# A change to a kernel

A Trainium2 kernel in raw Bass. Each change is traced through the code before it is run; then its result is given, and at the end why.

## The inputs

The reference program's inputs, by name, type and shape:

~~~text
x: float32 [16, 128, 256]
ctx_1024: float32 [16, 128, 128]
fside_BxSx2_0: float32 [16, 128, 2]
L0_xattn_Wq: float32 [256, 256]
L0_xattn_Wkv: float32 [128, 512]
L0_xattn_Wout: float32 [256, 256]
L0_xattn_bout: float32 [256]
L0_ffn_gate_w: float32 [32, 256]
L0_ffn_w_gate_up: float32 [32, 256, 352]
L0_ffn_w_down: float32 [32, 176, 256]
L0_ffn_ws_gate_up: float32 [256, 704]
L0_ffn_ws_down: float32 [352, 256]
~~~

## The kernel

This version passes the check below. Parts that the changes do not touch are left out, as marked.

~~~python
from contextlib import ExitStack
import numpy as np
import concourse.bass as bass
from concourse import mybir
ALU = mybir.AluOpType
ACT = mybir.ActivationFunctionType
AX = mybir.AxisListType
F32 = mybir.dt.float32
F16 = mybir.dt.float16
U32 = mybir.dt.uint32
P = 128
NB, D, DC = 16, 256, 128
NH, HD = 32, 8
QUADS, SLOT = NH // 4, 32
DK = D // P
MAXROW = 3 * HD
HALF = SLOT // 2
SCALE = float(1.0 / np.sqrt(np.float32(HD)))
EPS = 1e-5
TWO_PI = 6.283185
BIG = 12582912.0
NE, INNER, TOPK, CAP = 32, 176, 6, 48
GROUPS, TOPG = 8, 3
SHARED = 2 * INNER
ROUTE_SCALE = 16.0
WUP = 64.0
RESIDENT = 10
IH = INNER // 2
T = NB * P
NPAIR, LANE = NE // 2, 64
GANG = 4
USED = LANE + CAP
FIND = 8
HUGE, USED_UP = 3.0e38, -3.0e38
class Batch:
    def __init__(self, half, par):
        self.half, self.par = half + par // 2, par % 2
# ... lines 38 to 40 left out
def at_least(eng, sem, count):
    if not isinstance(count, int) or count > 0:
        eng.wait_ge(sem, count)
def build(nc, x, ctx_in, pos, wq, wkv, wout, bout, gate_w, w_gu, w_dn, ws_gu, ws_dn, out):
    with ExitStack() as es:
        def keep(name, shape, dt=F32):
            return es.enter_context(nc.sbuf_tensor(name, shape, dt))
        def sem(name):
            return es.enter_context(nc.semaphore(name))
        X = keep("X", [P, NB, D])
        identf = keep("identf", [P, P])
# ... lines 52 to 64 left out
        self.sem = sem
# ... lines 66 to 74 left out
    def load_first(self, eng, pair, part):
        if part < 2:
            eng.dma_start(self.first_gu[:, pair, part], self.pairs_gu[:, pair, part]).then_inc(self.first_in, 16)
        else:
            eng.dma_start(self.first_dn[:, pair], self.pairs_dn[:, pair]).then_inc(self.first_in, 16)
    def load(self, eng, pair):
        place = pair % len(self.gu)
        for e in range(2):
            eng.dma_start(self.gu[place][:, e], self.w_gu[:, 2 * pair + e]).then_inc(self.pair_in[place], 16)
        eng.dma_start(self.dn[place], self.w_dn[:, 2 * pair:2 * pair + 2]).then_inc(self.pair_in[place], 16)
# ... lines 85 to 89 left out
class Ahead:
# ... lines 91 to 98 left out
    def load(self, eng, part, raw):
        gate_w, ws_gu, ws_dn = self.sources
        if part < DK:
            eng.dma_start(raw[:, part, :], ws_gu[part * P:part * P + P]).then_inc(self.wsg_in, 16)
        if part == DK:
            eng.dma_start(self.WSD[:, 0:2, :], ws_dn[0:2 * P].rearrange("(c p) n -> p c n", p=P)).then_inc(self.w2_in, 16)
        if part == DK + 1:
            eng.dma_start(self.WSD[0:SHARED - 2 * P, 2, :], ws_dn[2 * P:SHARED]).then_inc(self.w2_in, 16)
            eng.dma_start(self.gw[:, :], gate_w).then_inc(self.gw_in, 16)
    def split_hi(self, act, raw):
        act.wait_ge(self.wsg_in, 16 * DK)
        act.activation(self.WSG[:, :, 0, :], raw[:, :, :], ACT.Copy, scale=WUP).then_inc(self.wsg_hi, 1)
    def split_lo(self, dve, raw):
        dve.wait_ge(self.wsg_hi, 1)
        dve.scalar_tensor_tensor(out=self.WSG[:, :, 1, :], in0=raw[:, :, :], scalar=WUP, in1=self.WSG[:, :, 0, :],
                                 op0=ALU.mult, op1=ALU.subtract).then_inc(self.wsg_lo, 1)
    PARTS = DK + 2
def attention(nc, sem, X, identf, st2, ring, ahead, x, ctx_in, pos, wq, wkv, wout, bout):
    with ExitStack() as es:
        def sb(name, shape, dt=F32):
            return es.enter_context(nc.sbuf_tensor(name, shape, dt))
        POS = sb("POS", [P, NB, 2])
        WQ = sb("WQ", [P, DK, D])
        WKV = sb("WKV", [P, 2 * D])
        WO = sb("WO", [P, DK, D])
        BO = sb("BO", [P, D])
        identh = sb("identh", [P, P], F16)
        CT = [sb(f"CT{i}", [P, DC]) for i in range(2)]
        xn = sb("xn", [P, D])
        xcT = [sb(f"xcT{i}", [P, 3, P]) for i in range(2)]
        t1 = sb("t1", [P, 2 * D])
        t2 = sb("t2", [P, 2 * D])
        rot = sb("rot", [P, 2 * D])
        tokst = [sb(f"tokst{i}", [P, 2, NH, SLOT], F16) for i in range(2)]
        qst = [sb(f"qst{i}", [P, QUADS, P], F16) for i in range(2)]
        kT = sb("kT", [P, QUADS, P], F16)
        kz = [sb(f"kz{i}", [P, 4, QUADS, P], F16) for i in range(2)]
        V = [sb(f"V{i}", [P, NH * SLOT + SLOT]) for i in range(2)]
# ... lines 137 to 140 left out
        OT = sb("OT", [P, 4, P])
        rec = sb("rec", [P, NH // 2, 2])
        attn = sb("attn", [P, D])
        attnT = sb("attnT", [P, DK, P])
        st1 = sb("st1", [P, NB, 6])
        mv1 = sb("mv1", [P, NB, 2])
        rs1 = sb("rs1", [P, NB, 1])
        nb1 = sb("nb1", [P, NB, 1])
        ang = sb("ang", [P, 2, NB, 2, 2])
        turns = sb("turns", [P, 2, NB, 2, 2])
        raw_wsg = sb("raw_wsg", [P, DK, 2 * SHARED])
        RC = sb("RC", [P, NB, 4, 2])
        RS = sb("RS", [P, NB, 4, 2])
        bank = [es.enter_context(nc.psum_tensor(f"bank{i}", [P, 512], F32)) for i in range(8)]
        SB, STB, OB, M0, M1 = bank[0:2], bank[2:4], bank[4:6], bank[6], bank[7]
        x_in = [sem(f"x_in{i}") for i in range(4)]
        pos_in, w_in, bo_in = sem("pos_in"), sem("w_in"), sem("bo_in")
        ctx_in_s = [sem(f"ctx_in{i}") for i in range(2)]
        consts, consts2, kz_zero = sem("consts"), sem("consts2"), sem("kz_zero")
        mx_zero = sem("mx_zero")
        stat1, mv1_ok, std1, rs1_ok = sem("stat1"), sem("mv1_ok"), sem("std1"), sem("rs1_ok")
        turn_s, sin_s, rope_tab = sem("turn_s"), sem("sin_s"), sem("rope_tab")
        xn_ok, x_biased = sem("xn_ok"), sem("x_biased")
        xcT_mm, xcT_ok = sem("xcT_mm"), sem("xcT_ok")
        qk_mm, rope_ok, tokst_ok = sem("qk_mm"), sem("rope_ok"), sem("tokst_ok")
        rot_ok, hi_ok = ([sem(f"{n}_{w}") for w in "qk"] for n in ("rot_ok", "hi_ok"))
        qstT_mm, kstT_mm, qst_ok, kT_ok = sem("qstT_mm"), sem("kstT_mm"), sem("qst_ok"), sem("kT_ok")
        kz_in = [sem(f"kz_in{i}") for i in range(2)]
# ... lines 169 to 172 left out
        ob_mm, rec_ok, attn_ok = sem("ob_mm"), sem("rec_ok"), sem("attn_ok")
        attnT_mm, attnT_ok, wo_mm, x1_ok, st2_ok = (sem(n) for n in ("attnT_mm", "attnT_ok", "wo_mm", "x1_ok", "st2_ok"))
        xr = x.rearrange("b p d -> p b d")
        def periods(eng, period):
            for n in range(-3, 2):
                period(Batch(n // 2, n % 2))
            with eng.Fori(0, 5) as i:
                for u in range(2):
                    period(Batch(i, 2 + u))
            for n in range(12, NB + 2):
                period(Batch(n // 2, n % 2))
        def inside(b, lo=0, hi=NB - 1):
            return not isinstance(b.n, int) or lo <= b.n <= hi
        def split(eng, m):
            at_least(eng, rope_ok, m.n + 1)
            at_least(eng, tokst_ok, 2 * m.n)
            for w in (1, 0):
                part = slice(w * D, w * D + D)
                eng.tensor_tensor(rot[:, part], t1[:, part], t2[:, part], ALU.add).then_inc(rot_ok[w], 1)
            for w in (1, 0):
                eng.wait_ge(consts2, 6)
                at_least(eng, rot_ok[w], m.n + 1)
                hi = tokst[m.par][:, w, :, 0:HD]
                r = rot[:, w * D:w * D + D].rearrange("p (h d) -> p h d", d=HD)
                eng.tensor_copy(hi, r).then_inc(hi_ok[w], 1)
                eng.wait_ge(consts2, 6)
                at_least(eng, hi_ok[w], m.n + 1)
                a = (2 - w) * HD
                eng.tensor_tensor(tokst[m.par][:, w, :, a:a + HD], r, hi, ALU.subtract)
                a = (1 + w) * HD
                eng.tensor_copy(tokst[m.par][:, w, :, a:a + HD], hi).then_inc(tokst_ok, 1)
        block = es.enter_context(nc.Block())
        @block.sync
        def _(sp):
            sp.dma_start(POS[:, :, :], pos.rearrange("b p a -> p b a")).then_inc(pos_in, 16)
            for c in range(4):
                sp.dma_start(X[:, 4 * c:4 * c + 4, :], xr[:, 4 * c:4 * c + 4, :]).then_inc(x_in[c], 16)
                if c == 0:
                    sp.dma_start(CT[0][:, :], ctx_in[0]).then_inc(ctx_in_s[0], 16)
                    sp.dma_start(WQ[:, :, :], wq.rearrange("(c p) n -> p c n", p=P)).then_inc(w_in, 16)
                    sp.dma_start(WKV[:, :], wkv).then_inc(w_in, 16)
                    sp.dma_start(WO[:, :, :], wout.rearrange("(c p) n -> p c n", p=P)).then_inc(w_in, 16)
                    sp.dma_start(BO[:, :], bout.rearrange("(a n) -> a n", a=1).broadcast_to([P, D])).then_inc(bo_in, 16)
            def period(b):
                m1, m4 = b + 1, b + 4
                if inside(m1):
                    if isinstance(b.n, int) and b.n < 1:
                        sp.wait_ge(kz_zero, 2)
                        sp.wait_ge(kT_ok, m1.n + 1)
                    else:
                        sp.wait_ge(exp_ok, QUADS * b.n)
                    for j in range(4):
                        sp.dma_start(kz[m1.par][32 * j:32 * j + 32, j, :, :],
                                     kT[32 * j:32 * j + 32, :, :]).then_inc(kz_in[m1.par], 16)
                for g in (1, 3, 5, 7):
                    who, half = (b, (g + 3) // 2) if g < 5 else (m1, (g - 5) // 2)
                    if inside(who):
                        k = 4 * who.n + half
                        sp.wait_ge(mxs_ok, k + 1)
                        sp.dma_start(qst[who.par][MAXROW:P:SLOT, 2 * half:2 * half + 2, :],
                                     mxs[half % 2][:, :]).then_inc(mr_in[half % 2], 16)
                    if g == 1 and inside(m4):
                        at_least(sp, xcT_mm, m4.n - 1)
                        sp.wait_ge(consts, 2)
                        sp.dma_start(CT[m4.par][:, :], ctx_in[m4.n]).then_inc(ctx_in_s[m4.par], 16)
            periods(sp, period)
        @block.gpsimd
        def _(pool):
            pool.memset(identf[:, :], 0.0).then_inc(consts, 1)
            pool.memset(identh[:, :], 0.0).then_inc(consts, 1)
            pool.wait_ge(consts, 2)
            for m in (identf, identh):
                pool.affine_select(out=m[:, :], in_=m[:, :], compare_op=ALU.not_equal, fill=1.0, base=0,
                                   pattern=[[-1, P]], channel_multiplier=1).then_inc(consts2, 1)
            for i in range(2):
                pool.memset(tokst[i][:, :, :, MAXROW:SLOT], 0.0).then_inc(consts2, 1)
            pool.wait_ge(consts2, 4)
            for i in range(2):
                pool.memset(tokst[i][:, 1, :, MAXROW:MAXROW + 1], 1.0).then_inc(consts2, 1)
            for i in range(2):
                pool.memset(V[i][:, :], 0.0).then_inc(consts, 1)
            pool.wait_ge(consts, 4)
            for i in range(2):
                pool.memset(Vh[i][:, :, :, HD], 1.0).then_inc(consts, 1)
            pool.memset(ahead.zero[:, :], 0.0).then_inc(ahead.zero_ok, 1)
            def add_bias(m):
                at_least(pool, xn_ok, m.n + 1)
                pool.tensor_tensor(X[:, m.n, :], X[:, m.n, :], BO[:, :], ALU.add).then_inc(x_biased, 1)
            pool.wait_ge(bo_in, 16)
            def period(b):
                if inside(b + 3):
                    add_bias(b + 3)
                    if isinstance(b.n, int) and b.n == -3:
                        for i in range(2):
                            pool.memset(kz[i][:, :, :, :].rearrange("p j q t -> p (j q t)").bitcast(F32), 0.0).then_inc(kz_zero, 1)
                    if not (isinstance(b.n, int) and b.n == -3):
                        split(pool, b + 3)
            periods(pool, period)
        @block.scalar
        def _(act):
            act.wait_ge(turn_s, 5)
            act.activation(ang[:, :, :, :, :], turns[:, :, :, :, :], ACT.Sin, scale=TWO_PI).then_inc(sin_s, 1)
            def std(a, e, k):
                act.wait_ge(mv1_ok, 2 * k + 2)
                act.activation(rs1[:, a:e, 0], nb1[:, a:e, 0], ACT.Sqrt).then_inc(std1, 1)
            std(0, 4, 0)
            def norm(m):
                act.wait_ge(rs1_ok, 2 if isinstance(m.n, int) and m.n < 4 else 4)
                at_least(act, xcT_mm, m.n)
                act.activation(xn[:, :], X[:, m.n, :], ACT.Identity, bias=nb1[:, m.n, :],
                               scale=rs1[:, m.n, :]).then_inc(xn_ok, 1)
            def evac_xcT(m):
                at_least(act, xcT_mm, m.n + 1)
                at_least(act, v_mm, m.n - 1)
                act.copy(xcT[m.par][:, :, :], M1[:, 0:3 * P].rearrange("p (c t) -> p c t", c=3)).then_inc(xcT_ok, 1)
            norm(Batch(0, 0))
            def period(b):
                m1, m2, m3, m4, o = b + 1, b + 2, b + 3, b + 4, b + -1
                for g in range(QUADS):
                    if g == 6 and inside(o):
                        act.wait_ge(attnT_mm, o.n + 1)
                        at_least(act, wo_mm, o.n)
                        act.copy(attnT[:, :, :], OB[o.par][:, D:2 * D].rearrange("p (c t) -> p c t", c=DK)).then_inc(attnT_ok, 1)
                    if inside(b):
                        act.wait_ge(st_mm, QUADS * b.n + g + 1)
                        at_least(act, pv_mm, QUADS * b.n + g - 3)
                        act.activation(pw[g % 4][:, :], STB[g % 2][:, :], ACT.Exp, scale=SCALE).then_inc(exp_ok, 1)
                    if g == 0 and inside(m1):
                        at_least(act, v_mm, m1.n + 1)
                        act.wait_ge(consts, 6)
                        at_least(act, pv_mm, QUADS * b.n)
                        act.copy(Vh[m1.par][:, :, :, 0:HD], M0[:, 0:D].rearrange("p (f h d) -> p f h d", f=2, d=HD)).then_inc(v_ok, 1)
                    if g == 0 and inside(m3):
                        evac_xcT(m3)
                    if g == 1 and inside(o):
                        evac_OT(o)
                    if g == 1 and inside(m1):
                            at_least(act, qstT_mm, m1.n + 1)
                            at_least(act, st_mm, QUADS * b.n)
                            act.copy(qst[m1.par][:, :, :], M0[:, :].bitcast(F16).rearrange("p (q t) -> p q t", q=QUADS)).then_inc(qst_ok, 1)
                    if g == 4 and inside(m4):
                        norm(m4)
                    if g == 4 and isinstance(b.n, int) and b.n == -1:
                        std(4, NB, 1)
                    if g in (1, 4, 6) and not isinstance(b.n, int):
                        ring.load_first(act, b.n - 2, (1, 4, 6).index(g))
                    if g in (3, 6) and isinstance(b.n, int) and 12 <= b.n < 12 + ahead.PARTS // 2:
                        ahead.load(act, 2 * (b.n - 12) + g // 6, raw_wsg)
                    if g == 7 and isinstance(b.n, int) and b.n == 14:
                        ahead.split_hi(act, raw_wsg)
                    if g == 6 and inside(m2):
                        at_least(act, kstT_mm, m2.n + 1)
                        if inside(m1):
                            act.wait_ge(kz_in[m1.par], 64 * (m1.half + 1))
                        act.copy(kT[:, :, :], M0[:, :].bitcast(F16).rearrange("p (q t) -> p q t", q=QUADS)).then_inc(kT_ok, 1)
            def evac_OT(m):
                act.wait_ge(pv_mm, QUADS * m.n + QUADS)
                at_least(act, ob_mm, m.n)
                act.copy(OT[:, :, :], OB[m.par][:, :].rearrange("p (q t) -> p q t", q=4)).then_inc(OT_ok, 1)
            periods(act, period)
        @block.vector
        def _(dve):
            freq = [float(np.float32(10000.0) ** np.float32(-f / 2)) for f in range(2)]
            dve.wait_ge(pos_in, 16)
            for f in range(2):
                for c in range(2):
                    dve.tensor_scalar(turns[:, c, :, :, f], POS[:, :, :], freq[f] / (2 * np.pi), 0.25 * c,
                                      ALU.mult, ALU.add).then_inc(turn_s, 1)
            for i in range(2):
                dve.memset(mx[i][:, :], 0.0).then_inc(mx_zero, 1)
            dve.wait_ge(turn_s, 4)
            dve.tensor_scalar(ang[:, :, :, :, :], turns[:, :, :, :, :], BIG, BIG, ALU.add, ALU.subtract).then_inc(rope_tab, 1)
            dve.wait_ge(rope_tab, 1)
            dve.tensor_tensor(turns[:, :, :, :, :], turns[:, :, :, :, :], ang[:, :, :, :, :], ALU.subtract).then_inc(turn_s, 1)
            def statistics(a, e, k):
                for j in range(a, e):
                    if j % 4 == 0:
                        dve.wait_ge(x_in[j // 4], 16)
                    dve.bn_stats(st1[:, j, :], X[:, j, :]).then_inc(stat1, 1)
                for j in range(a, e):
                    dve.wait_ge(stat1, j + 1)
                    ins = dve.bn_aggr(mv1[:, j, :], st1[:, j, :])
                ins.then_inc(mv1_ok, 1)
                dve.wait_ge(mv1_ok, 2 * k + 1)
                dve.tensor_scalar(nb1[:, a:e, 0], mv1[:, a:e, 1], EPS, None, ALU.add).then_inc(mv1_ok, 1)
                if k == 0:
                    dve.wait_ge(sin_s, 1)
                    sin = ang[:, 0].rearrange("p b a f -> p b (a f)")
                    cos = ang[:, 1].rearrange("p b a f -> p b (a f)")
                    for r in range(2):
                        dve.tensor_copy(RC[:, :, :, r], cos)
                        dve.tensor_scalar(RS[:, :, :, r], sin, -1.0 if r == 0 else 1.0, None, ALU.mult).then_inc(rope_tab, 1)
                dve.wait_ge(std1, k + 1)
                dve.reciprocal(rs1[:, a:e, 0], rs1[:, a:e, 0]).then_inc(rs1_ok, 1)
                dve.wait_ge(rs1_ok, 2 * k + 1)
                dve.scalar_tensor_tensor(out=nb1[:, a:e, 0], in0=mv1[:, a:e, 0], scalar=-1.0, in1=rs1[:, a:e, 0],
                                         op0=ALU.mult, op1=ALU.mult).then_inc(rs1_ok, 1)
            statistics(0, 4, 0)
            dve.wait_ge(mx_zero, 2)
            dve.wait_ge(rope_tab, 3)
            def rope_cos(m):
                at_least(dve, qk_mm, m.n + 1)
                at_least(dve, rot_ok[0], m.n)
                o1 = t1[:, :].rearrange("p (x a) -> p x a", a=8)
                rc = RC[:, m.n].rearrange("p a r -> p (a r)").unsqueeze(1).broadcast_to([P, 2 * NH, 8])
                dve.tensor_tensor(o1, M1[:, :].rearrange("p (x a) -> p x a", a=8), rc, ALU.mult)
            def rope_sin(m):
                qk = M1[:, :].rearrange("p (x a r) -> p x a r", a=4, r=2)
                o2 = t2[:, :].rearrange("p (x a r) -> p x a r", a=4, r=2)
                for r in range(2):
                    rs = RS[:, m.n, :, r].unsqueeze(1).broadcast_to([P, 2 * NH, 4])
                    ins = dve.tensor_tensor(o2[:, :, :, r], qk[:, :, :, 1 - r], rs, ALU.mult)
                ins.then_inc(rope_ok, 1)
            def row_max(m, u):
                dve.wait_ge(s_mm, QUADS * m.n + u + 1)
                if not (isinstance(m.n, int) and 4 * m.n + u // 2 < 2):
                    dve.wait_ge(mxT_mm, 4 * m.n + u // 2 - 1)
                dve.tensor_reduce(mx[u // 2 % 2][:, u % 2:8:2], SB[u % 2][:, :].rearrange("p (j t) -> p j t", j=4),
                                  axis=AX.X, op=ALU.max, negate=True).then_inc(max_ok, 1)
            def evac_max(m, half):
                k = 4 * m.n + half
                dve.wait_ge(mxT_mm, k + 1)
                at_least(dve, mr_in[half % 2], 16 * (2 * m.n + half // 2))
                dve.tensor_copy(mxs[half % 2][:, :], SB[1][0:8, 0:P // 2].bitcast(F16)).then_inc(mxs_ok, 1)
            def normalise(m):
                at_least(dve, ob_mm, m.n + 1)
                ob = OB[m.par][:, :].rearrange("p (x f s) -> p x f s", f=2, s=HALF)
                at_least(dve, attn_ok, m.n)
                dve.reciprocal(rec[:, :, :], ob[:, :, :, HD]).then_inc(rec_ok, 1)
                at_least(dve, attnT_mm, m.n)
                dve.wait_ge(rec_ok, m.n + 1)
                dve.tensor_tensor(attn[:, :].rearrange("p (f x d) -> p x f d", f=2, d=HD), ob[:, :, :, 0:HD],
                                  rec[:, :, :].unsqueeze(3).broadcast_to([P, NH // 2, 2, HD]), ALU.mult).then_inc(attn_ok, 1)
            def add_out(m):
                dve.wait_ge(wo_mm, m.n + 1)
                dve.wait_ge(x_biased, m.n + 1)
                dve.tensor_tensor(X[:, m.n, :], OB[m.par][:, 0:D], X[:, m.n, :], ALU.add).then_inc(x1_ok, 1)
            def statistics2(m):
                dve.wait_ge(x1_ok, m.n + 1)
                dve.wait_ge(rope_tab, 3)
                dve.bn_stats(st2[:, m.n, :], X[:, m.n, :]).then_inc(st2_ok, 1)
            def period(b):
                m1, m3, o, o2 = b + 1, b + 3, b + -1, b + -2
                for g in range(QUADS):
                    if g % 2 == 1:
                        who, half = (b, (g + 3) // 2) if g < 5 else (m1, (g - 5) // 2)
                        if inside(who):
                            evac_max(who, half)
                    who, u = (b, g + 5) if g < 3 else (m1, g - 3)
                    if inside(who):
                        row_max(who, u)
                    if g == 0 and inside(o2):
                        add_out(o2)
                    if g == 1 and inside(o2):
                        statistics2(o2)
                    if g == 3 and inside(m3):
                        rope_cos(m3)
                    if g == 4 and inside(o):
                        normalise(o)
                    if g == 6 and inside(m3):
                        rope_sin(m3)
                    if g == 6 and isinstance(b.n, int) and b.n == -3:
                        split(dve, m3)
                    if g == 6 and isinstance(b.n, int) and b.n == -2:
                        statistics(4, NB, 1)
                    if g == 7 and isinstance(b.n, int) and b.n == 15:
                        ahead.split_lo(dve, raw_wsg)
            periods(dve, period)
        @block.tensor
        def _(pe):
            pe.wait_ge(consts2, 2)
            def transpose_xc(m):
                at_least(pe, xn_ok, m.n + 1)
                pe.wait_ge(ctx_in_s[m.par], 16 * (m.half + 1))
                at_least(pe, rope_ok, m.n)
                for c in range(DK):
                    pe.transpose(M1[:, c * P:c * P + P], xn[:, c * P:c * P + P], identf[:, :])
                pe.transpose(M1[:, DK * P:DK * P + P], CT[m.par][:, :], identf[:, :]).then_inc(xcT_mm, 1)
            def project_k(m):
                at_least(pe, xcT_ok, m.n + 1)
                pe.matmul(M1[:, D:2 * D], xcT[m.par][:, DK, :], WKV[:, 0:D], start=True, stop=True)
            def project_q(m):
                for c in range(DK):
                    ins = pe.matmul(M1[:, 0:D], xcT[m.par][:, c, :], WQ[:, c, :], start=(c == 0), stop=(c == DK - 1))
                ins.then_inc(qk_mm, 1)
            def transpose_q(m):
                at_least(pe, tokst_ok, 2 * m.n + 2)
                at_least(pe, v_ok, m.n + 1)
                for q in range(QUADS):
                    ins = pe.transpose(M0[:, q * 64:q * 64 + 64].bitcast(F16), tokst[m.par][:, 0, 4 * q:4 * q + 4, :], identh[:, :])
                ins.then_inc(qstT_mm, 1)
            def transpose_k(m):
                at_least(pe, tokst_ok, 2 * m.n + 1)
                at_least(pe, qst_ok, m.n)
                for q in range(QUADS):
                    ins = pe.transpose(M0[:, q * 64:q * 64 + 64].bitcast(F16), tokst[m.par][:, 1, 4 * q:4 * q + 4, :], identh[:, :])
                ins.then_inc(kstT_mm, 1)
            def project_v(m):
                at_least(pe, kT_ok, m.n + 1)
                pe.matmul(M0[:, 0:D], xcT[m.par][:, DK, :], WKV[:, D:2 * D], start=True, stop=True).then_inc(v_mm, 1)
            def logits_q(m, u):
                if u == 0:
                    at_least(pe, qst_ok, m.n + 1)
                    pe.wait_ge(kz_in[m.par], 64 * (m.half + 1))
                at_least(pe, max_ok, QUADS * m.n + u - 1)
                if u % 2:
                    at_least(pe, mxs_ok, 4 * m.n + u // 2)
                pe.matmul(SB[u % 2][:, :], qst[m.par][:, u, :], kz[m.par][:, :, u, :], start=True, stop=True).then_inc(s_mm, 1)
# ... lines 481 to 483 left out
            def logits_k(m, g):
# ... lines 485 to 491 left out
                ins.then_inc(st_mm, 1)
            def weigh_values(m, g):
                pe.wait_ge(exp_ok, QUADS * m.n + g + 1)
                if g == 0:
                    at_least(pe, v_ok, m.n + 1)
                    at_least(pe, x1_ok, m.n - 1)
                for j in range(4):
                    a = (4 * g + j) * SLOT
                    ins = pe.matmul(OB[m.par][32 * j:32 * j + 32, (g % 4) * P:(g % 4) * P + P], V[m.par][:, a:a + SLOT],
                                    pw[g % 4][:, j * P:j * P + P], start=(g == 0), stop=(g >= 4), tile_position=(0, 32 * j),
                                    skip_group_check=True)
                ins.then_inc(pv_mm, 1)
            def transpose_outputs(m):
                pe.wait_ge(OT_ok, m.n + 1)
                for q in range(4):
                    ins = pe.transpose(OB[m.par][:, q * P:q * P + P], OT[:, q, :], identf[:, :])
                ins.then_inc(ob_mm, 1)
            def transpose_attn(m):
                pe.wait_ge(attn_ok, m.n + 1)
                for c in range(DK):
                    ins = pe.transpose(OB[m.par][:, D + c * P:D + c * P + P], attn[:, c * P:c * P + P], identf[:, :])
                ins.then_inc(attnT_mm, 1)
            def project_out(m):
                pe.wait_ge(attnT_ok, m.n + 1)
                for c in range(DK):
                    ins = pe.matmul(OB[m.par][:, 0:D], attnT[:, c, :], WO[:, c, :], start=(c == 0), stop=(c == DK - 1))
                ins.then_inc(wo_mm, 1)
            pe.wait_ge(w_in, 48)
            def period(b):
                m1, m2, m3, o = b + 1, b + 2, b + 3, b + -1
                for g in range(QUADS):
                    if inside(b):
                        logits_k(b, g)
                    if g % 2 == 1:
                        who, half = (b, (g + 3) // 2) if g < 5 else (m1, (g - 5) // 2)
                        if inside(who):
                            transpose_max(who, half)
                    who, u = (b, g + 5) if g < 3 else (m1, g - 3)
                    if inside(who):
                        logits_q(who, u)
                    if g == 0 and inside(m1):
                        project_v(m1)
                    if g == 0 and inside(o):
                        for q in range(6, QUADS):
                            weigh_values(o, q)
                    if g in (4, 6) and inside(b):
                        for q in range(3 * g // 2 - 6, 3 * g // 2 - 3):
                            weigh_values(b, q)
                    if g == 0 and inside(m3):
                        transpose_xc(m3)
                    if g == 1 and inside(m1):
                        transpose_q(m1)
                    if g == 1 and inside(m3):
                        project_k(m3)
                    if g == 2 and inside(m3):
                        project_q(m3)
                    if g == 3 and inside(o):
                        transpose_outputs(o)
                    if g == 5 and inside(o):
                        transpose_attn(o)
                    if g == 5 and inside(m2):
                        transpose_k(m2)
                    if g == 7 and inside(o):
                        project_out(o)
            periods(pe, period)
def mixture(nc, sem, X, identf, st2, ring, ahead, out):
    G4, R = 4, CAP // 4
    FC = [(0, 128), (128, 128), (256, SHARED - 256)]
    SPLIT = [(c, a, b) for c in range(DK) for a, b in ((0, 0), (0, 1), (1, 0))]
    AHEAD = 3
    HB = 6
    H_STORED = [16 * len(range(i, NB // 2, HB // 2)) for i in range(HB // 2)]
    ROW = D + NE
    SAME = [sum(GANG - i for i in range(j)) * P for j in range(GANG + 1)]
    YW = 5
    with ExitStack() as es:
        def sb(name, shape, dt=F32):
            return es.enter_context(nc.sbuf_tensor(name, shape, dt))
        table = nc.dram_tensor("table", (T, ROW), F32, kind="Internal").ap()
        gw, WSG, WSD, zero, gw_in, w2_in = ahead.gw, ahead.WSG, ahead.WSD, ahead.zero, ahead.gw_in, ahead.w2_in
        acc = nc.dram_tensor("acc", (T + GANG * P, D), F32, kind="Internal").ap()
# ... lines 573 to 612 left out
        spread = xbT[:, 0, 0:NPAIR * P // 2].bitcast(F16).rearrange("p (k l) -> p k l", k=NPAIR)
# ... lines 614 to 623 left out
        bank = [es.enter_context(nc.psum_tensor(f"mbank{i}", [P, 512], F32)) for i in range(8)]
        GU, TB, LG = bank[0:4], bank[5:7], bank[7]
        DN = bank[4], bank[7]
        XB = bank[5], bank[0], bank[6], bank[1]
        EB, YB, ET = bank[0:2], bank[3:5], bank[5:7]
        ZB = bank[2], bank[7]
# ... lines 630 to 650 left out
        def tiles(k, half=None):
# ... lines 652 to 663 left out
        def _(sp):
            for j in range(NB // 2):
                sp.wait_ge(h_ok, 2 * j + 2)
                i = j % (HB // 2)
                sp.dma_start(table[2 * j * P:2 * j * P + 2 * P, 0:D].rearrange("(b p) d -> p b d", p=P),
                             h[:, 2 * i:2 * i + 2, :]).then_inc(h_in[i], 16)
            sp.wait_ge(ahead.zero_ok, 1)
            sp.dma_start(out[T:T + CAP, :], zero[0:CAP, :]).then_inc(zero_in, 16)
            sp.dma_start(acc[T:T + GANG * P, :].rearrange("(b p) d -> p b d", p=P), zero[:, :].unsqueeze(1).broadcast_to([P, GANG, D])).then_inc(zero_in, 16)
            sp.wait_ge(wt_ok, 1)
            sp.dma_start(table[:, D:ROW].rearrange("(b p) e -> p b e", p=P), wt[:, :, :]).then_inc(wt_in, 16)
            for k in range(4):
                if k == 3:
                    sp.wait_ge(up_mm, 12)
                    ring.load(sp, RESIDENT)
                sp.wait_ge(ro_ok, 4 * k + 4)
                sp.dma_start(acc[512 * k:512 * k + 512, :].rearrange("(b p) d -> p b d", p=P), X[:, 4 * k:4 * k + 4, :]).then_inc(ro_in, 16)
            sp.wait_ge(ro_in, 16 * 4)
            ring.load(sp, RESIDENT + 1)
            for k in range(RESIDENT + 2, NPAIR):
                sp.wait_ge(y_mm, k - RESIDENT - 1)
                ring.load(sp, k)
            for j in range(GANG):
                sp.wait_ge(add_in[j], 16 * (NPAIR // GANG))
            for k in range(4):
                rows = slice(T // 4 * k, T // 4 * k + T // 4)
                sp.dma_start(out[rows, :].rearrange("(p r) d -> p (r d)", p=P), acc[rows, :].rearrange("(p r) d -> p (r d)", p=P)).then_inc(sum_in, 16)
            sp.wait_ge(zero_in, 32)
            sp.wait_ge(sum_in, 64)
# ... lines 693 to 779 left out
            def norm(m):
                at_least(act, hT_mm, m - HB + 1)
                at_least(act, h_in[m % HB // 2], 16 * (m // HB))
                act.activation(h[:, m % HB, :], X[:, m, :], ACT.Identity, bias=nb2[:, m:m + 1],
                               scale=rs2[:, m:m + 1]).then_inc(h_ok, 1)
# ... lines 785 to 1161 left out
_INS = ["x", "ctx_1024", "fside_BxSx2_0", "L0_xattn_Wq", "L0_xattn_Wkv", "L0_xattn_Wout", "L0_xattn_bout",
        "L0_ffn_gate_w", "L0_ffn_w_gate_up", "L0_ffn_w_down", "L0_ffn_ws_gate_up", "L0_ffn_ws_down"]
def kernel(**inputs):
# ... lines 1165 to 1168 left out
    for name in _INS:
        a = np.ascontiguousarray(inputs[name])
        arrays[f"in_{name}"] = a
        args.append(nc.dram_tensor(f"in_{name}", a.shape, F32, kind="ExternalInput").ap())
    out = nc.dram_tensor("out", (T + CAP, D), F32, kind="ExternalOutput").ap()
# ... lines 1174 to 1177 left out
~~~

## The check

Each version is built for the chip and then run in the instruction-level simulator with its race detector on. The run must end, and the outputs must be finite and agree with the reference within bounds. A version can fail by a data race, a semaphore race, a deadlock, NaN or inf, wrong values, a read of memory that it has not written, or a refusal by the build. The simulator fills memory that was never written with NaN and refuses most reads of bytes that still belong to an earlier tile.

## Change 1, to the kernel above

~~~diff
--- before.py
+++ after.py
@@ -12,6 +12,7 @@
 NB, D, DC = 16, 256, 128
 NH, HD = 32, 8
 QUADS, SLOT = NH // 4, 32
+XPART = [0, 1, 6, 11, NB]
 DK = D // P
 MAXROW = 3 * HD
 HALF = SLOT // 2
@@ -129,6 +130,7 @@
         t1 = sb("t1", [P, 2 * D])
         t2 = sb("t2", [P, 2 * D])
         rot = sb("rot", [P, 2 * D])
+        qk = sb("qk", [P, 2 * D])
         tokst = [sb(f"tokst{i}", [P, 2, NH, SLOT], F16) for i in range(2)]
         qst = [sb(f"qst{i}", [P, QUADS, P], F16) for i in range(2)]
         kT = sb("kT", [P, QUADS, P], F16)
@@ -145,6 +147,7 @@
         st1 = sb("st1", [P, NB, 6])
         mv1 = sb("mv1", [P, NB, 2])
         rs1 = sb("rs1", [P, NB, 1])
+        power = sb("power", [P, NB])
         nb1 = sb("nb1", [P, NB, 1])
         ang = sb("ang", [P, 2, NB, 2, 2])
         turns = sb("turns", [P, 2, NB, 2, 2])
@@ -158,11 +161,11 @@
         ctx_in_s = [sem(f"ctx_in{i}") for i in range(2)]
         consts, consts2, kz_zero = sem("consts"), sem("consts2"), sem("kz_zero")
         mx_zero = sem("mx_zero")
-        stat1, mv1_ok, std1, rs1_ok = sem("stat1"), sem("mv1_ok"), sem("std1"), sem("rs1_ok")
+        stat1, mv1_ok, rs1_ok = sem("stat1"), sem("mv1_ok"), sem("rs1_ok")
         turn_s, sin_s, rope_tab = sem("turn_s"), sem("sin_s"), sem("rope_tab")
         xn_ok, x_biased = sem("xn_ok"), sem("x_biased")
         xcT_mm, xcT_ok = sem("xcT_mm"), sem("xcT_ok")
-        qk_mm, rope_ok, tokst_ok = sem("qk_mm"), sem("rope_ok"), sem("tokst_ok")
+        qk_mm, qk_ok, rope_ok, tokst_ok = sem("qk_mm"), sem("qk_ok"), sem("rope_ok"), sem("tokst_ok")
         rot_ok, hi_ok = ([sem(f"{n}_{w}") for w in "qk"] for n in ("rot_ok", "hi_ok"))
         qstT_mm, kstT_mm, qst_ok, kT_ok = sem("qstT_mm"), sem("kstT_mm"), sem("qst_ok"), sem("kT_ok")
         kz_in = [sem(f"kz_in{i}") for i in range(2)]
@@ -183,6 +186,17 @@
                 period(Batch(n // 2, n % 2))
         def inside(b, lo=0, hi=NB - 1):
             return not isinstance(b.n, int) or lo <= b.n <= hi
+        def rope(eng, m, source):
+            at_least(eng, rot_ok[0], m.n)
+            o1 = t1[:, :].rearrange("p (x a) -> p x a", a=8)
+            rc = RC[:, m.n].rearrange("p a r -> p (a r)").unsqueeze(1).broadcast_to([P, 2 * NH, 8])
+            eng.tensor_tensor(o1, source[:, :].rearrange("p (x a) -> p x a", a=8), rc, ALU.mult)
+            pairs = source[:, :].rearrange("p (x a r) -> p x a r", a=4, r=2)
+            o2 = t2[:, :].rearrange("p (x a r) -> p x a r", a=4, r=2)
+            for r in range(2):
+                rs = RS[:, m.n, :, r].unsqueeze(1).broadcast_to([P, 2 * NH, 4])
+                ins = eng.tensor_tensor(o2[:, :, :, r], pairs[:, :, :, 1 - r], rs, ALU.mult)
+            ins.then_inc(rope_ok, 1)
         def split(eng, m):
             at_least(eng, rope_ok, m.n + 1)
             at_least(eng, tokst_ok, 2 * m.n)
@@ -206,13 +220,14 @@
         def _(sp):
             sp.dma_start(POS[:, :, :], pos.rearrange("b p a -> p b a")).then_inc(pos_in, 16)
             for c in range(4):
-                sp.dma_start(X[:, 4 * c:4 * c + 4, :], xr[:, 4 * c:4 * c + 4, :]).then_inc(x_in[c], 16)
+                part = slice(XPART[c], XPART[c + 1])
+                sp.dma_start(X[:, part, :], xr[:, part, :]).then_inc(x_in[c], 16)
                 if c == 0:
                     sp.dma_start(CT[0][:, :], ctx_in[0]).then_inc(ctx_in_s[0], 16)
+                    sp.dma_start(WKV[:, :], wkv).then_inc(w_in, 16)
                     sp.dma_start(WQ[:, :, :], wq.rearrange("(c p) n -> p c n", p=P)).then_inc(w_in, 16)
-                    sp.dma_start(WKV[:, :], wkv).then_inc(w_in, 16)
-                    sp.dma_start(WO[:, :, :], wout.rearrange("(c p) n -> p c n", p=P)).then_inc(w_in, 16)
-                    sp.dma_start(BO[:, :], bout.rearrange("(a n) -> a n", a=1).broadcast_to([P, D])).then_inc(bo_in, 16)
+            sp.dma_start(BO[:, :], bout.rearrange("(a n) -> a n", a=1).broadcast_to([P, D])).then_inc(bo_in, 16)
+            sp.dma_start(WO[:, :, :], wout.rearrange("(c p) n -> p c n", p=P)).then_inc(bo_in, 16)
             def period(b):
                 m1, m4 = b + 1, b + 4
                 if inside(m1):
@@ -258,26 +273,35 @@
             def add_bias(m):
                 at_least(pool, xn_ok, m.n + 1)
                 pool.tensor_tensor(X[:, m.n, :], X[:, m.n, :], BO[:, :], ALU.add).then_inc(x_biased, 1)
-            pool.wait_ge(bo_in, 16)
+            pool.memset(power[:, :], -0.5).then_inc(consts, 1)
+            pool.wait_ge(consts, 5)
+            def spread(a, e, k):
+                pool.wait_ge(mv1_ok, k + 1)
+                pool.tensor_tensor(rs1[:, a:e, 0], nb1[:, a:e, 0], power[:, a:e], ALU.pow).then_inc(rs1_ok, 1)
+            spread(0, 1, 0)
+            spread(1, 4, 1)
+            pool.wait_ge(xn_ok, 1)
+            for i in range(2):
+                pool.memset(kz[i][:, :, :, :].rearrange("p j q t -> p (j q t)").bitcast(F32), 0.0).then_inc(kz_zero, 1)
+            pool.wait_ge(bo_in, 32)
             def period(b):
+                if isinstance(b.n, int) and b.n == -1:
+                    spread(4, NB, 2)
                 if inside(b + 3):
                     add_bias(b + 3)
-                    if isinstance(b.n, int) and b.n == -3:
-                        for i in range(2):
-                            pool.memset(kz[i][:, :, :, :].rearrange("p j q t -> p (j q t)").bitcast(F32), 0.0).then_inc(kz_zero, 1)
                     if not (isinstance(b.n, int) and b.n == -3):
+                        if isinstance(b.n, int) and b.n == -2:
+                            pool.wait_ge(rope_tab, 3)
+                        pool.wait_ge(qk_ok, b.n + 3)
+                        rope(pool, b + 3, qk)
                         split(pool, b + 3)
             periods(pool, period)
         @block.scalar
         def _(act):
             act.wait_ge(turn_s, 5)
             act.activation(ang[:, :, :, :, :], turns[:, :, :, :, :], ACT.Sin, scale=TWO_PI).then_inc(sin_s, 1)
-            def std(a, e, k):
-                act.wait_ge(mv1_ok, 2 * k + 2)
-                act.activation(rs1[:, a:e, 0], nb1[:, a:e, 0], ACT.Sqrt).then_inc(std1, 1)
-            std(0, 4, 0)
             def norm(m):
-                act.wait_ge(rs1_ok, 2 if isinstance(m.n, int) and m.n < 4 else 4)
+                act.wait_ge(rs1_ok, 6 if not isinstance(m.n, int) or m.n > 3 else 4 if m.n else 2)
                 at_least(act, xcT_mm, m.n)
                 act.activation(xn[:, :], X[:, m.n, :], ACT.Identity, bias=nb1[:, m.n, :],
                                scale=rs1[:, m.n, :]).then_inc(xn_ok, 1)
@@ -289,22 +313,26 @@
             def period(b):
                 m1, m2, m3, m4, o = b + 1, b + 2, b + 3, b + 4, b + -1
                 for g in range(QUADS):
-                    if g == 6 and inside(o):
-                        act.wait_ge(attnT_mm, o.n + 1)
-                        at_least(act, wo_mm, o.n)
-                        act.copy(attnT[:, :, :], OB[o.par][:, D:2 * D].rearrange("p (c t) -> p c t", c=DK)).then_inc(attnT_ok, 1)
                     if inside(b):
                         act.wait_ge(st_mm, QUADS * b.n + g + 1)
                         at_least(act, pv_mm, QUADS * b.n + g - 3)
                         act.activation(pw[g % 4][:, :], STB[g % 2][:, :], ACT.Exp, scale=SCALE).then_inc(exp_ok, 1)
                     if g == 0 and inside(m1):
                         at_least(act, v_mm, m1.n + 1)
-                        act.wait_ge(consts, 6)
+                        act.wait_ge(consts, 7)
                         at_least(act, pv_mm, QUADS * b.n)
                         act.copy(Vh[m1.par][:, :, :, 0:HD], M0[:, 0:D].rearrange("p (f h d) -> p f h d", f=2, d=HD)).then_inc(v_ok, 1)
                     if g == 0 and inside(m3):
                         evac_xcT(m3)
-                    if g == 1 and inside(o):
+                    if g == 2 and inside(m3) and not (isinstance(b.n, int) and b.n == -3):
+                        at_least(act, qk_mm, m3.n + 1)
+                        at_least(act, rope_ok, m3.n)
+                        act.copy(qk[:, :], M1[:, :]).then_inc(qk_ok, 1)
+                    if g == 5 and inside(o):
+                        act.wait_ge(attnT_mm, o.n + 1)
+                        at_least(act, wo_mm, o.n)
+                        act.copy(attnT[:, :, :], OB[o.par][:, D:2 * D].rearrange("p (c t) -> p c t", c=DK)).then_inc(attnT_ok, 1)
+                    if g == 0 and inside(o):
                         evac_OT(o)
                     if g == 1 and inside(m1):
                             at_least(act, qstT_mm, m1.n + 1)
@@ -312,19 +340,12 @@
                             act.copy(qst[m1.par][:, :, :], M0[:, :].bitcast(F16).rearrange("p (q t) -> p q t", q=QUADS)).then_inc(qst_ok, 1)
                     if g == 4 and inside(m4):
                         norm(m4)
-                    if g == 4 and isinstance(b.n, int) and b.n == -1:
-                        std(4, NB, 1)
                     if g in (1, 4, 6) and not isinstance(b.n, int):
                         ring.load_first(act, b.n - 2, (1, 4, 6).index(g))
                     if g in (3, 6) and isinstance(b.n, int) and 12 <= b.n < 12 + ahead.PARTS // 2:
                         ahead.load(act, 2 * (b.n - 12) + g // 6, raw_wsg)
                     if g == 7 and isinstance(b.n, int) and b.n == 14:
                         ahead.split_hi(act, raw_wsg)
-                    if g == 6 and inside(m2):
-                        at_least(act, kstT_mm, m2.n + 1)
-                        if inside(m1):
-                            act.wait_ge(kz_in[m1.par], 64 * (m1.half + 1))
-                        act.copy(kT[:, :, :], M0[:, :].bitcast(F16).rearrange("p (q t) -> p q t", q=QUADS)).then_inc(kT_ok, 1)
             def evac_OT(m):
                 act.wait_ge(pv_mm, QUADS * m.n + QUADS)
                 at_least(act, ob_mm, m.n)
@@ -346,43 +367,30 @@
             dve.tensor_tensor(turns[:, :, :, :, :], turns[:, :, :, :, :], ang[:, :, :, :, :], ALU.subtract).then_inc(turn_s, 1)
             def statistics(a, e, k):
                 for j in range(a, e):
-                    if j % 4 == 0:
-                        dve.wait_ge(x_in[j // 4], 16)
+                    if j in XPART:
+                        dve.wait_ge(x_in[XPART.index(j)], 16)
                     dve.bn_stats(st1[:, j, :], X[:, j, :]).then_inc(stat1, 1)
                 for j in range(a, e):
-                    dve.wait_ge(stat1, j + 1)
+                    dve.wait_ge(stat1, j + k + 1)
                     ins = dve.bn_aggr(mv1[:, j, :], st1[:, j, :])
-                ins.then_inc(mv1_ok, 1)
-                dve.wait_ge(mv1_ok, 2 * k + 1)
+                ins.then_inc(stat1, 1)
+                dve.wait_ge(stat1, e + k + 1)
                 dve.tensor_scalar(nb1[:, a:e, 0], mv1[:, a:e, 1], EPS, None, ALU.add).then_inc(mv1_ok, 1)
-                if k == 0:
-                    dve.wait_ge(sin_s, 1)
-                    sin = ang[:, 0].rearrange("p b a f -> p b (a f)")
-                    cos = ang[:, 1].rearrange("p b a f -> p b (a f)")
-                    for r in range(2):
-                        dve.tensor_copy(RC[:, :, :, r], cos)
-                        dve.tensor_scalar(RS[:, :, :, r], sin, -1.0 if r == 0 else 1.0, None, ALU.mult).then_inc(rope_tab, 1)
-                dve.wait_ge(std1, k + 1)
-                dve.reciprocal(rs1[:, a:e, 0], rs1[:, a:e, 0]).then_inc(rs1_ok, 1)
+            def factors(a, e, k):
                 dve.wait_ge(rs1_ok, 2 * k + 1)
                 dve.scalar_tensor_tensor(out=nb1[:, a:e, 0], in0=mv1[:, a:e, 0], scalar=-1.0, in1=rs1[:, a:e, 0],
                                          op0=ALU.mult, op1=ALU.mult).then_inc(rs1_ok, 1)
-            statistics(0, 4, 0)
+            statistics(0, 1, 0)
+            factors(0, 1, 0)
+            dve.wait_ge(sin_s, 1)
+            sin = ang[:, 0].rearrange("p b a f -> p b (a f)")
+            cos = ang[:, 1].rearrange("p b a f -> p b (a f)")
+            for r in range(2):
+                dve.tensor_copy(RC[:, :, :, r], cos)
+                dve.tensor_scalar(RS[:, :, :, r], sin, -1.0 if r == 0 else 1.0, None, ALU.mult).then_inc(rope_tab, 1)
+            statistics(1, 4, 1)
             dve.wait_ge(mx_zero, 2)
             dve.wait_ge(rope_tab, 3)
-            def rope_cos(m):
-                at_least(dve, qk_mm, m.n + 1)
-                at_least(dve, rot_ok[0], m.n)
-                o1 = t1[:, :].rearrange("p (x a) -> p x a", a=8)
-                rc = RC[:, m.n].rearrange("p a r -> p (a r)").unsqueeze(1).broadcast_to([P, 2 * NH, 8])
-                dve.tensor_tensor(o1, M1[:, :].rearrange("p (x a) -> p x a", a=8), rc, ALU.mult)
-            def rope_sin(m):
-                qk = M1[:, :].rearrange("p (x a r) -> p x a r", a=4, r=2)
-                o2 = t2[:, :].rearrange("p (x a r) -> p x a r", a=4, r=2)
-                for r in range(2):
-                    rs = RS[:, m.n, :, r].unsqueeze(1).broadcast_to([P, 2 * NH, 4])
-                    ins = dve.tensor_tensor(o2[:, :, :, r], qk[:, :, :, 1 - r], rs, ALU.mult)
-                ins.then_inc(rope_ok, 1)
             def row_max(m, u):
                 dve.wait_ge(s_mm, QUADS * m.n + u + 1)
                 if not (isinstance(m.n, int) and 4 * m.n + u // 2 < 2):
@@ -394,15 +402,17 @@
                 dve.wait_ge(mxT_mm, k + 1)
                 at_least(dve, mr_in[half % 2], 16 * (2 * m.n + half // 2))
                 dve.tensor_copy(mxs[half % 2][:, :], SB[1][0:8, 0:P // 2].bitcast(F16)).then_inc(mxs_ok, 1)
-            def normalise(m):
-                at_least(dve, ob_mm, m.n + 1)
+            def normalise(m, part):
                 ob = OB[m.par][:, :].rearrange("p (x f s) -> p x f s", f=2, s=HALF)
-                at_least(dve, attn_ok, m.n)
-                dve.reciprocal(rec[:, :, :], ob[:, :, :, HD]).then_inc(rec_ok, 1)
-                at_least(dve, attnT_mm, m.n)
-                dve.wait_ge(rec_ok, m.n + 1)
-                dve.tensor_tensor(attn[:, :].rearrange("p (f x d) -> p x f d", f=2, d=HD), ob[:, :, :, 0:HD],
-                                  rec[:, :, :].unsqueeze(3).broadcast_to([P, NH // 2, 2, HD]), ALU.mult).then_inc(attn_ok, 1)
+                if part == 0:
+                    at_least(dve, ob_mm, m.n + 1)
+                    at_least(dve, attn_ok, m.n)
+                    dve.reciprocal(rec[:, :, :], ob[:, :, :, HD]).then_inc(rec_ok, 1)
+                else:
+                    at_least(dve, attnT_mm, m.n)
+                    dve.wait_ge(rec_ok, m.n + 1)
+                    dve.tensor_tensor(attn[:, :].rearrange("p (f x d) -> p x f d", f=2, d=HD), ob[:, :, :, 0:HD],
+                                      rec[:, :, :].unsqueeze(3).broadcast_to([P, NH // 2, 2, HD]), ALU.mult).then_inc(attn_ok, 1)
             def add_out(m):
                 dve.wait_ge(wo_mm, m.n + 1)
                 dve.wait_ge(x_biased, m.n + 1)
@@ -411,9 +421,16 @@
                 dve.wait_ge(x1_ok, m.n + 1)
                 dve.wait_ge(rope_tab, 3)
                 dve.bn_stats(st2[:, m.n, :], X[:, m.n, :]).then_inc(st2_ok, 1)
+            def evac_kT(m):
+                at_least(dve, kstT_mm, m.n + 1)
+                if inside(m + -1):
+                    dve.wait_ge(kz_in[(m + -1).par], 64 * ((m + -1).half + 1))
+                dve.tensor_copy(kT[:, :, :], M0[:, :].bitcast(F16).rearrange("p (q t) -> p q t", q=QUADS)).then_inc(kT_ok, 1)
             def period(b):
-                m1, m3, o, o2 = b + 1, b + 3, b + -1, b + -2
+                m1, m2, m3, o, o2 = b + 1, b + 2, b + 3, b + -1, b + -2
                 for g in range(QUADS):
+                    if g == 0 and inside(o2):
+                        add_out(o2)
                     if g % 2 == 1:
                         who, half = (b, (g + 3) // 2) if g < 5 else (m1, (g - 5) // 2)
                         if inside(who):
@@ -421,20 +438,20 @@
                     who, u = (b, g + 5) if g < 3 else (m1, g - 3)
                     if inside(who):
                         row_max(who, u)
-                    if g == 0 and inside(o2):
-                        add_out(o2)
                     if g == 1 and inside(o2):
                         statistics2(o2)
-                    if g == 3 and inside(m3):
-                        rope_cos(m3)
-                    if g == 4 and inside(o):
-                        normalise(o)
-                    if g == 6 and inside(m3):
-                        rope_sin(m3)
-                    if g == 6 and isinstance(b.n, int) and b.n == -3:
+                    if g in (3, 4) and inside(o):
+                        normalise(o, g - 3)
+                    if g == 6 and inside(m2):
+                        evac_kT(m2)
+                    if g == 3 and isinstance(b.n, int) and b.n == -3:
+                        dve.wait_ge(qk_mm, 1)
+                        rope(dve, m3, M1)
+                        factors(1, 4, 1)
                         split(dve, m3)
-                    if g == 6 and isinstance(b.n, int) and b.n == -2:
-                        statistics(4, NB, 1)
+                    if g == 7 and isinstance(b.n, int) and b.n == -2:
+                        statistics(4, NB, 2)
+                        factors(4, NB, 2)
                     if g == 7 and isinstance(b.n, int) and b.n == 15:
                         ahead.split_lo(dve, raw_wsg)
             periods(dve, period)
@@ -444,7 +461,9 @@
             def transpose_xc(m):
                 at_least(pe, xn_ok, m.n + 1)
                 pe.wait_ge(ctx_in_s[m.par], 16 * (m.half + 1))
-                at_least(pe, rope_ok, m.n)
+                at_least(pe, qk_ok, m.n - 1)
+                if isinstance(m.n, int) and m.n == 1:
+                    pe.wait_ge(rope_ok, 1)
                 for c in range(DK):
                     pe.transpose(M1[:, c * P:c * P + P], xn[:, c * P:c * P + P], identf[:, :])
                 pe.transpose(M1[:, DK * P:DK * P + P], CT[m.par][:, :], identf[:, :]).then_inc(xcT_mm, 1)
@@ -513,10 +532,15 @@
                 ins.then_inc(attnT_mm, 1)
             def project_out(m):
                 pe.wait_ge(attnT_ok, m.n + 1)
+                if isinstance(m.n, int) and m.n == 0:
+                    pe.wait_ge(bo_in, 32)
                 for c in range(DK):
                     ins = pe.matmul(OB[m.par][:, 0:D], attnT[:, c, :], WO[:, c, :], start=(c == 0), stop=(c == DK - 1))
                 ins.then_inc(wo_mm, 1)
-            pe.wait_ge(w_in, 48)
+            def keep_warm(n):
+                for i in range(n):
+                    pe.matmul(OB[1][:, 0:2 * P], identh[:, :], identf[:, :].bitcast(F16), start=True, stop=True)
+            keep_warm(30)
             def period(b):
                 m1, m2, m3, o = b + 1, b + 2, b + 3, b + -1
                 for g in range(QUADS):
@@ -531,25 +555,30 @@
                         logits_q(who, u)
                     if g == 0 and inside(m1):
                         project_v(m1)
-                    if g == 0 and inside(o):
-                        for q in range(6, QUADS):
-                            weigh_values(o, q)
-                    if g in (4, 6) and inside(b):
-                        for q in range(3 * g // 2 - 6, 3 * g // 2 - 3):
-                            weigh_values(b, q)
                     if g == 0 and inside(m3):
                         transpose_xc(m3)
+                        if isinstance(b.n, int) and b.n == -3:
+                            keep_warm(4)
+                            pe.wait_ge(w_in, 32)
+                    if g == 0 and inside(o):
+                        for q in range(4, QUADS):
+                            weigh_values(o, q)
+                    if g == 4 and inside(b):
+                        for q in range(4):
+                            weigh_values(b, q)
                     if g == 1 and inside(m1):
                         transpose_q(m1)
                     if g == 1 and inside(m3):
                         project_k(m3)
                     if g == 2 and inside(m3):
                         project_q(m3)
+                        if isinstance(b.n, int) and b.n < -1:
+                            keep_warm(12 if b.n == -3 else 6)
                     if g == 3 and inside(o):
                         transpose_outputs(o)
                     if g == 5 and inside(o):
                         transpose_attn(o)
-                    if g == 5 and inside(m2):
+                    if g == 6 and inside(m2):
                         transpose_k(m2)
                     if g == 7 and inside(o):
                         project_out(o)
~~~

### Trace

**Step 1: the hunks.**
- `XPART = [0, 1, 6, 11, NB]`: the split of the X loads over `x_in[0..3]`.
- New SBUF `qk` (2048 bytes per partition) and `power` (64 bytes); semaphore `std1` goes, `qk_ok` comes.
- `rope(eng, m, source)` replaces `rope_cos`/`rope_sin`; it touches t1, t2, RC, RS, `rope_ok`.
- sync: X parts; WKV before WQ; BO and WO both on `bo_in`; `w_in` now reaches 32.
- gpsimd: memset of `power` on `consts`, `wait_ge(consts, 5)`, `spread` (pow) on `rs1_ok`, kz memsets moved, rope of tiles 1 to 15.
- scalar: `std` goes, `norm` thresholds become 2/4/6, M1 is copied to `qk`, attnT moves to g 5, evac_OT to g 0, the kT copy leaves, `consts` threshold 6 becomes 7.
- vector: new stat1/mv1_ok/rs1_ok counts, `factors`, two-part `normalise`, `evac_kT`, `add_out` earlier.
- tensor: `transpose_xc` waits, `keep_warm` into OB[1], weigh_values regrouped as 0..3 and 4..7, transpose_k at g 6.

**Step 2: do the statistics counts agree?** k=0: one bn_stats gives stat1 1, bn_aggr gives 2, wait e+k+1 = 2. k=1: three more give 5, the waits are 3, 4, 5, aggr gives 6, wait 4+1+1 = 6. k=2: twelve give 18, the waits are 7..18, aggr gives 19, wait 19. The x_in waits fall at j = 0, 1, 6, 11, the starts of the four loads. mv1_ok reaches 1, 2, 3 and `spread` waits k+1. rs1_ok alternates Pool and Vector: 1, 2, 3, 4, 5, 6. spread(1) needs mv1_ok 2, which Vector raises after factors(0) in its queue, so norm(0)'s wait for 2 is not met early. These counts close.

**Step 3: is `power` written before the pow reads it?** Counting `consts` on gpsimd: identf 1, identh 2, `V[0]` 3, `V[1]` 4, `Vh[0]` 5, `Vh[1]` 6. Then `pool.memset(ahead.zero...)` goes to another semaphore, and `pool.memset(power[:, :], -0.5).then_inc(consts, 1)` is the 7th. The next line is `pool.wait_ge(consts, 5)`. Five is reached when `Vh[0]` is done; the power memset may still be in flight. scalar's own wait moved from 6 to 7, which confirms the count of seven.

**Step 4: does anything else order that memset before the read?** spread(0, 1, 0) waits `mv1_ok >= 1`. Vector raises it from `statistics(0, 1, 0)`, which waits on `x_in[0]` and stat1; before it Vector waited on pos_in, turn_s and rope_tab. None of these waits on Pool. So `pool.tensor_tensor(rs1[:, a:e, 0], nb1[:, a:e, 0], power[:, a:e], ALU.pow)` follows the memset only by issue order on one queue. Does queue order suffice? The Trainium skill's GPSIMD page says completion gates what waits on the semaphore and does not hold back the next Pool instruction. The unsafe case it measured is one core reading another's partitions, whereas here each core reads its own partitions, so silicon may well come out right. The printed kernel, however, guards every such pair: `wait_ge(consts, 2)` before affine_select, `wait_ge(consts, 4)` before the Vh writes, and hi_ok and rot_ok inside `split`. Here the guard exists but its count is two short, so no semaphore orders the write to `power` before its read.

**Step 5: kT now comes from Vector. Does the sync DMA still follow it?** For b >= 1 sync waits only `exp_ok, QUADS * b.n`, which used to imply the Scalar copy. Take b = 2: the DMA reads kT of tile 3, written by evac_kT(3) in Vector's period 1, g 6. Sync, in its period 1 at g = 7, waits `mxs_ok >= 4*2+1+1 = 10`. That tenth increment is evac_max(2, 1) in Vector's period 1, g 7, after evac_kT in the same queue. For b = -1 and 0 the kT_ok wait remains. The overwrite of kT waits kz_in of the previous tile. Closed by the mxs_ok wait.

**Step 6: qk, M1 and tokst.** Scalar writes qk for tile m after qk_mm m+1 and rope_ok m; tile 1 is increment 1 of qk_ok, and Pool waits `b.n + 3` = 1. transpose_xc(2) waits qk_ok 1; transpose_xc(1) waits rope_ok 1, Vector's reading of M1. Pool thus reads SBUF, never PSUM. tokst of tile m-2 was read by transpose_q at g 1, before project_q(m) at g 2, and Pool follows it through qk_mm and qk_ok.

**Step 7: can the new order deadlock?** exp(b,4) needs pv_mm 8b+1; weigh(b,0) at PE g 4 needs only exp(b,0). exp(b,7) needs 8b+4, which the same group of four supplies. exp(b+1,0) needs 8b+5, given at the next g 0; evac_OT needs 8b+8 from the same place. Vector's factors(4, NB, 2) at b = -2 waits for Pool's b = -1, which needs only qk_ok 1 and earlier splits. No cycle appears in the printed lines; logits_k's own waits are left out.

**Step 8: PSUM groups and late weights.** In period b the other PE writers use OB of the opposite parity, so the bits set by weigh 0..3 survive until 4..7. keep_warm writes OB[1] only for b < -1, and weigh(1, 0) starts with a clear. The bitcast halves of 1.0 are finite. project_out(0) waits bo_in 32 for WO, and project_k comes after w_in 32. These close.

**Step 9: remaining operands.** evac_kT reads PSUM on Vector into SBUF, which is allowed. Whether pow is accepted on GpSimd the Trainium skill does not say.

**Step 10: weighing.** The short count in `pool.wait_ge(consts, 5)` does not depend on timing: no semaphore path leads from the power memset to the first pow. A race detector that wants a semaphore between dependent Pool instructions should report it as a data race at spread(0, 1, 0), early in the run. What remains for a pass is that Pool's queue order is accepted for this pair.

Verdict before the run: it fails with a data race (chance of passing: 13 in 100).

### Result

The version failed with a data race.

~~~text
RaceCondition: Single-core race (core 0)
READ(power) without proper synchronization with prior op WRITE(power) which is Pool instruction #19, but this READ is only synchronized with Pool instructions through #16.
Prior Instruction I-269 :  PL Memset out=[dt.float32@power_set:[[16, 128], [1, 16]]] mode=Const constant=3204448256  update:S[consts]++1
Current Instruction I-272 :  PL TensorTensor wait:S[mv1_ok]>=1 out=[dt.float32@rs1_set:[[16, 128], [1, 1]]] in=[dt.float32@nb1_set:[[16, 128], [1, 1]], dt.float32@power_set:[[16, 128], [1, 1]]] op=AluOpType.pow  update:S[rs1_ok]++1
~~~

## Trying a fix

Steps 3 and 4 found it: `I-269` is the `power` memset, the seventh increment of `consts`, while `I-272` is the pow of `spread(0, 1, 0)`, ordered on Pool only through #16 by `pool.wait_ge(consts, 5)`. The wait has to count seven; it then covers all three `spread` calls.

~~~diff
--- before.py
+++ after.py
@@ -275,5 +275,5 @@
                 pool.tensor_tensor(X[:, m.n, :], X[:, m.n, :], BO[:, :], ALU.add).then_inc(x_biased, 1)
             pool.memset(power[:, :], -0.5).then_inc(consts, 1)
-            pool.wait_ge(consts, 5)
+            pool.wait_ge(consts, 7)
             def spread(a, e, k):
                 pool.wait_ge(mv1_ok, k + 1)
~~~

Two identity memsets, two of V, two of Vh and one of `power` make exactly seven, all issued before the wait, so it is reachable and orders the write before every pow. It adds no buffer and no increment. The first run stopped early, so a later fault in the new `qk`, `kT` or `pv_mm` order may still show; the printed waits for these close, while `logits_k` and `transpose_max` are left out. Chance of passing: 82 in 100.

The patched version passed the check.

The pass confirms that waiting for all seven `consts` increments orders the `power` write before `spread`, and that no second fault lay behind it in the simulator; the patched version was not run on a chip. The patch cures the fault and keeps the whole change. Pool now also waits for the `Vh[1]` memset before its first pow. A wait in front of `spread(0, 1, 0)` alone is enough, as all three calls follow it.

## Why change 1 failed

The deciding rule is the check's own: a Pool read after a Pool write needs a wait or an explicit drain that covers the write. The code's other waits of this kind, such as `pool.wait_ge(consts, 2)` before the `affine_select`, follow it. Before the change no `power` existed: Scalar took the square root and Vector the reciprocal, ordered by `mv1_ok` and `std1`.

Whether a chip would suffer is unsettled. Both operands start at partition 0, so each core reads what it wrote itself, while the GPSIMD page's measured hazard concerns different cores.

The trace in hindsight. Steps 3 and 4 decided it, and both hold.

Step 7 is false in two places. "weigh(b,0) at PE g 4 needs only exp(b,0)": the code also waits `v_ok` at m.n + 1 and `x1_ok` at m.n - 1. "needs only qk_ok 1 and earlier splits": `spread(4, NB, 2)` also waits `mv1_ok` 3, and before it Pool waits `bo_in` 32, `rope_tab` 3 and, in `add_bias(1)`, `xn_ok` 2.

The patched version settles that no deadlock follows in the simulator, where step 7 had to leave `logits_k` open, and that pow on Pool builds and runs there, the doubt of step 9. Whether silicon tolerates the unguarded pair, raised in step 4, stays open.

To carry over. When a change adds a write that increments a semaphore shared with earlier instructions, and a later instruction reads what it wrote, recount every increment of that semaphore in issue order and check that the number waited for before the first reader includes the new write.
